# A change to a kernel

A Trainium2 kernel in raw Bass for eight cores. Each change is traced through the code before it is run; then its result is given, and at the end why.

## The inputs

From the reference program:

~~~python
kernel_name = 'mk_metaformer_d1_conv_nhwc512_r4_8652d1'
~~~

The reference program's inputs, by name, type and shape, before any split over the cores:

~~~text
x: float32 [32, 56, 56, 128]
L0_conv_w1: float32 [1, 1, 128, 64]
L0_conv_g1: float32 [64]
L0_conv_b1: float32 [64]
L0_conv_m1: float32 [64]
L0_conv_v1: float32 [64]
L0_conv_w2: float32 [3, 3, 2, 64]
L0_conv_g2: float32 [64]
L0_conv_b2: float32 [64]
L0_conv_m2: float32 [64]
L0_conv_v2: float32 [64]
L0_conv_w3: float32 [1, 1, 64, 128]
L0_conv_g3: float32 [128]
L0_conv_b3: float32 [128]
L0_conv_m3: float32 [128]
L0_conv_v3: float32 [128]
L0_ffn_Wa: float32 [3, 40, 40]
L0_ffn_ba: float32 [3, 40]
L0_ffn_Ws: float32 [3, 40, 40]
L0_ffn_bs: float32 [3, 40]
~~~

## The kernel

This version passes the check below. Parts that the changes do not touch are left out, as marked.

~~~python
from contextlib import ExitStack
import numpy as np
import concourse.bass as bass
from concourse import mybir
F32 = mybir.dt.float32
BF16 = mybir.dt.bfloat16
ALU = mybir.AluOpType
ACT = mybir.ActivationFunctionType
AX_X = mybir.AxisListType.X
P = 128
CORES = 8
BATCH_ALL, HEIGHT, WIDTH, C = 32, 56, 56, 128
BATCH = BATCH_ALL // CORES
CM = 64
HALF = CM // 2
PAIRS = BATCH // 2
NJ, NQ = 7, 8
NPAIR = (NJ + 1) // 2
NK, NO = 4, 2
RING = HEIGHT // (NK * NO)
GROUPS = PAIRS * RING
NT = NJ * P
NH = NT // NO
WPAD = 2
WROW = NJ * NQ * 2
WSLOT = WPAD + WROW
WLEN = RING * NK * WSLOT + 2 * WPAD
WIN_ROWS = (1, 2, 0, 3)
GE = 40
UNITS = 3
U0 = GE + 1
U1 = GE + 2
FW = 32
FB = UNITS * FW
NB = 3
NOUT = 6
YROWS = 32
YSTEP = 11
NIBBLE = 16
BN_EPS = 0.001
LN1_EPS, LN2_EPS = 1e-6, 1e-5
ROUND = float(2 ** 23)
BIG = float(2 ** 100)
F_NIB, F_HI, F_MID, F_LO, F_ONE, F_OFF = 0, 9, 15, 19, 21, 24
BEHIND = 5
ACT_TILES, ACT_FIRST, FIRST = 3, 2, 5
BASE_TILES, LAST_TILES, LAST = 1, 0, 4
LAST_FREE = 3
FIRST_TILES = 4
WARM = 7
KEEP_WARM = 5
STEPS = GROUPS + 12
FILLED, DRAINS, LAST_ROWS, LAST_CONV = 6, 14, 17, 19
N_VAR = 1
N_LN = N_VAR + 4
N_RS = 3
N_FEAT = 17
F_READ = 5
N_PICK = 2
N_POST = 8
K_ID, K_W16, K_IOTA, K_EPS, K_NHALF, K_PART = 0, 128, 176, 192, 206, 207
K_END = K_PART + 3
E_BN = K_END
E_W1 = E_BN + 4 * 4
EARLY = E_W1 + CM
# ... lines 66 to 70 left out
LATE = L_L2 + (2 * NB - 1) * YROWS
def build(nc, x, early, late, out):
    ctx = ExitStack()
    with ctx:
        def sb(name, shape, dt=F32):
            return ctx.enter_context(nc.sbuf_tensor(name, shape, dt))
        def sem(name):
            return ctx.enter_context(nc.semaphore(name))
# ... lines 79 to 86 left out
        l1_sb = late_sb[0:UNITS * U0, L_L1:L_L2].rearrange("p (s n) -> p s n", s=2)
# ... lines 88 to 109 left out
        o_sb = sb("o_sb", [P, RING, NJ, C])
# ... lines 111 to 113 left out
        rs_sb = sb("rs_sb", [P, RING, 4, 2 * NJ])
# ... lines 115 to 131 left out
        h0_sb = sb("h0_sb", [UNITS * U0, 3, 4 * P])
        h1_sb = sb("h1_sb", [UNITS * U1, 5 * P])
        yt_sb = sb("yt_sb", [NB * YROWS, P])
        both = sb("both", [P, 2, NJ, 3, 2])
# ... lines 136 to 141 left out
        pt = ctx.enter_context(nc.psum_tensor("pt", [P, 1024], F32))
        p3 = ctx.enter_context(nc.psum_tensor("p3", [P, 1024], F32))
        p1 = ctx.enter_context(nc.psum_tensor("p1", [P, 512], F32))
        p2 = ctx.enter_context(nc.psum_tensor("p2", [P, 512], F32))
        ph0 = ctx.enter_context(nc.psum_tensor("ph0", [P, 512], F32))
        pm = ctx.enter_context(nc.psum_tensor("pm", [P, 512], F32))
        ph1 = pm
        pyt = p1[0:NB * YROWS, 0:P]
        py = pt[:, NT:NT + NB * YROWS]
        early_loaded = sem("early_loaded")
# ... lines 152 to 165 left out
        rs_steps = sem("rs_steps")
# ... lines 167 to 175 left out
        feat_steps = sem("feat_steps")
# ... lines 177 to 180 left out
        h1_psum = sem("h1_psum")
        h1_ready = sem("h1_ready")
        yt_psum = sem("yt_psum")
        yt_ready = sem("yt_ready")
        y_psum = sem("y_psum")
        base_ready = sem("base_ready")
        base_act_ready = sem("base_act_ready")
        z_act_ready = sem("z_act_ready")
        pick_steps = sem("pick_steps")
        post_steps = sem("post_steps")
        BN3_DIAG = 3
        CONV3_SETUP = BN3_DIAG + 1 + 2 * NO
        N_SETUP = CONV3_SETUP + 9 + UNITS + 2
        N_BN = 5
        N_CLEARED = 7
        BN_SCALE1, BN_SCALE2, BN_SCALE3 = 0, 2, 3
        def at(g, count, stage, *part):
            if 0 <= g < count:
                stage(g, *part)
        def base_tiles(g):
            return LAST_TILES if g >= GROUPS - LAST else BASE_TILES
        def act_tiles(g):
            return ACT_FIRST if 1 <= g < FIRST else ACT_TILES
        def feature_rows(g):
            return (p2 if g >= GROUPS - LAST_FREE else ph0)[0:FB, 0:NB * P // 2].bitcast(BF16)
        def layer0_bank(g, c):
            if c == 2 and g == GROUPS - 1:
                return p3[:, 0:512]
            return p3[:, 512:1024] if c == 1 and g >= GROUPS - LAST_FREE else ph0
        def layer1_rows(g, c):
            if c == 2 and g == GROUPS - 1:
                return p2[0:UNITS * U1, 2 * P:3 * P]
            first, n = ((0, 2 * P), (2 * P, 2 * P), (0, P))[c]
            return ph1[0:UNITS * U1, first:first + n]
        with nc.Block() as block:
            @block.sync
            def _(sp):
                def load(g):
                    pair, v = divmod(g, RING)
                    if g >= RING:
                        sp.wait_ge(x1_steps, 2 * (g - RING + 1))
                    if g == 0:
                        sp.dma_start(x_sb[:, v, 0:FIRST_TILES].rearrange("p j c -> p (j c)"), x[g, :, 0:C * FIRST_TILES]).then_inc(x_begun, 16)
                        sp.dma_start(x_sb[:, v, FIRST_TILES:NJ].rearrange("p j c -> p (j c)"), x[g, :, C * FIRST_TILES:NT]).then_inc(x_loaded[v], 16)
                        return
                    if g == 1:
                        sp.wait_ge(x_begun, 16)
                    elif g < 5:
                        sp.wait_ge(x_loaded[g - 2], 16)
                    if g == 4:
                        sp.dma_start(late_sb[:], late).then_inc(late_loaded, 16)
                    sp.dma_start(x_sb[:, v].rearrange("p j c -> p (j c)"), x[g]).then_inc(x_loaded[v], 16)
                def copy_rows(g):
                    pair, v = divmod(g, RING)
                    sp.wait_ge(win_ready, 2 * g + 2)
                    k = NK * v
                    n = NK - 1 if v == RING - 1 else NK
                    sp.dma_start(win[CM:CM + HALF, :, WSLOT * (k + 1):WSLOT * (k + 1 + n)],
                                 win[HALF:CM, :, WSLOT * k:WSLOT * (k + n)]).then_inc(rows_copied[v], 16)
                    n = 1 if v == 0 else 0
                    sp.dma_start(win[CM + HALF:P, :, WSLOT * (k - 1 + n):WSLOT * (k + NK - 1)],
                                 win[0:HALF, :, WSLOT * (k + n):WSLOT * (k + NK)]).then_inc(rows_copied[v], 16)
                def store(g):
                    pair, v = divmod(g, RING)
                    sp.wait_ge(post_steps, N_POST * (g + 1))
                    sp.dma_start(out[g], o_sb[:, v].rearrange("p j c -> p (j c)")).then_inc(out_stored[v], 16)
                for step in range(STEPS):
                    if step < FILLED:
                        at(step, GROUPS, load)
                        at(step - 4, GROUPS, copy_rows)
                    elif step < DRAINS:
                        at(step, GROUPS, load)
                        at(step - 4, GROUPS, copy_rows)
                        at(step - 11, GROUPS, store)
                    else:
                        at(step - 4, GROUPS, copy_rows)
                        at(step - 11, GROUPS, store)
                for v in range(RING):
                    sp.wait_ge(out_stored[v], 16 * PAIRS)
            @block.tensor
            def _(pe):
                def warm_up(_):
                    for n in range(WARM):
                        nc.tensor.matmul(pm[:].rearrange("p (n c) -> p n c", c=P), ones[:], ones[:, None, :].to_broadcast([P, 4, P]),
                                         start=True, stop=True)
                def keep_warm(_):
                    nc.tensor.matmul(pm[:, 0:2 * P].rearrange("p (n c) -> p n c", c=P), ones[:], ones[:, None, :].to_broadcast([P, 2, P]),
                                     start=True, stop=True)
# ... lines 269 to 271 left out
                def spread_conv3(_):
                    pe.wait_ge(setup_steps, BN3_DIAG)
                    nc.tensor.matmul(p3[:, 0:2 * C], ones[:], diag[:], start=True, stop=True).then_inc(bn3_psum, 1)
                def transpose(g):
                    v = g % RING
                    pe.wait_ge(z_ready, g + 1)
                    pe.wait_ge(z_act_ready, g + 1)
                    if g >= 1:
                        pe.wait_ge(zt_ready, g)
                    shown = g - 8
                    if shown >= 0:
                        pe.wait_ge(pick_steps, N_PICK * shown + 1)
                    for j in range(NJ):
                        last = nc.tensor.transpose(pt[:, P * j:P * j + P], z_sb[:, v, j], ident)
                    last.then_inc(zt_psum, 1)
                def conv1(g):
                    v = g % RING
                    pe.wait_ge(zt_ready, g + 1)
                    if g >= 1:
                        pe.wait_ge(win_ready, 2 * g)
                    shown = min(g - 7, GROUPS - 1)
                    if shown >= 0:
                        pe.wait_ge(yt_ready, shown + 1)
                    for h in range(2):
                        for o in range(NO):
# ... lines 297 to 300 left out
                    last.then_inc(c1_psum, 1)
                def conv2(g, dx):
                    pair, v = divmod(g, RING)
                    if dx == 0:
# ... lines 305 to 323 left out
                def conv3(g):
                    v = g % RING
                    pe.wait_ge(h2_ready, 2 * (g + 1))
                    if g == 0:
                        pe.wait_ge(setup_steps, CONV3_SETUP)
                    if g >= 1:
                        pe.wait_ge(x1_steps, 2 * g - 1)
                    for j in range(NJ):
                        for o in range(NO):
                            last = nc.tensor.matmul(p3[CM * o:CM * o + CM, P * j:P * j + P], h2_sb[:, j, o], w3_sb[:, o],
                                                    start=True, stop=True)
                    last.then_inc(c3_psum, 1)
# ... lines 336 to 348 left out
                def cols(c):
                    return (0, 2 * P) if c < 2 else (2 * P, P)
                def layer0(g, c):
                    v = g % RING
                    if c == 0:
# ... lines 354 to 365 left out
                    last.then_inc(h0_psum, 1)
                def layer1(g, c):
                    if c == 0 and g >= 1:
                        pe.wait_ge(h1_ready, 2 * g)
                    if c == 2 and g < GROUPS - 1:
                        pe.wait_ge(h1_ready, 2 * g + 1)
                    pe.wait_ge(h0_ready, 3 * g + c + 1)
                    lo, n = cols(c)
                    for p in range(2):
                        last = nc.tensor.matmul(layer1_rows(g, c), l1_sb[:, p], h0_sb[:, c, n * p:n * p + n],
                                                start=(p == 0), stop=(p == 1))
                    last.then_inc(h1_psum, 1)
                def layer2(g):
                    v = g % RING
                    pe.wait_ge(h1_ready, 2 * g + 2)
                    if g >= 1:
                        pe.wait_ge(yt_ready, g)
                    newest = min(g + 6, GROUPS - 1)
                    if newest >= 0:
                        pe.wait_ge(win_ready, 2 * (newest + 1))
                    for c, b in ((0, 0), (0, 1), (2, 2), (1, 0), (1, 1)):
                        w = l2_sb[:, 2 * b + (c if b < 2 else 0)]
                        last = nc.tensor.matmul(pyt[YROWS * b:YROWS * (b + 1)], w, h1_sb[:, 2 * P * c + P * (b % 2):2 * P * c + P * (b % 2) + P],
                                                start=(c != 1), stop=(c != 0), skip_group_check=True)
                    last.then_inc(yt_psum, 1)
                def outputs(g):
                    v = g % RING
                    pe.wait_ge(yt_ready, g + 1)
                    if g >= 1:
                        pe.wait_ge(pick_steps, N_PICK * (g - 1) + 1)
                    t = min(g + 7, GROUPS - 1)
                    if t >= 0:
                        pe.wait_ge(zt_ready, t + 1)
                    nc.tensor.transpose(py, yt_sb[:], ident[0:NB * YROWS, 0:NB * YROWS]).then_inc(y_psum, 1)
                for step in range(STEPS):
                    if step < FILLED:
# ... lines 402 to 406 left out
                        at(step - 2, KEEP_WARM, keep_warm)
                        at(step - 2, GROUPS, conv1)
                        at(step - 5, GROUPS, conv3)
                    elif step < LAST_ROWS:
                        if step > FILLED:
                            at(step - 3, GROUPS, conv1)
                        at(step - 5, GROUPS, conv2, 0)
                        at(step - 8, GROUPS, features)
                        at(step - 9, GROUPS, layer1, 2)
                        at(step - 10, GROUPS, outputs)
                        at(step - 5, GROUPS, conv2, 1)
                        at(step - 5, GROUPS, conv2, -1)
                        at(step - 9, GROUPS, layer2)
                        at(step - 8, GROUPS, layer0, 0)
                        at(step - 2, GROUPS, transpose)
                        at(step - 8, GROUPS, layer1, 0)
                        at(step - 8, GROUPS, layer0, 1)
                        at(step - 2, KEEP_WARM, keep_warm)
                        at(step - 5, GROUPS, conv3)
                        at(step - 8, GROUPS, layer0, 2)
                        at(step - 8, GROUPS, layer1, 1)
                    elif step < LAST_CONV + 1:
                        at(step - 8, GROUPS, features)
                        at(step - 3, GROUPS, conv1)
                        at(step - 5, GROUPS, conv2, 0)
                        at(step - 10, GROUPS, outputs)
                        at(step - 9, GROUPS, layer1, 2)
                        at(step - 8, GROUPS, layer0, 0)
                        at(step - 5, GROUPS, conv2, 1)
                        at(step - 2, GROUPS, transpose)
                        at(step - 5, GROUPS, conv2, -1)
                        at(step - 9, GROUPS, layer2)
                        at(step - 8, GROUPS, layer0, 1)
                        at(step - 8, GROUPS, layer1, 0)
                        at(step - 5, GROUPS, conv3)
                        at(step - 8, GROUPS, layer0, 2)
                        at(step - 8, GROUPS, layer1, 1)
                    else:
                        if step == LAST_CONV + 1:
                            at(step - 10, GROUPS, outputs)
                        at(step - 8, GROUPS, features)
                        at(step - 9, GROUPS, layer1, 2)
                        at(step - 8, GROUPS, layer0, 0)
                        at(step - 8, GROUPS, layer0, 1)
                        if step > LAST_CONV + 1:
                            at(step - 8, GROUPS, layer0, 2)
                            at(step - 10, GROUPS, outputs)
                        at(step - 9, GROUPS, layer2)
                        at(step - 8, GROUPS, layer1, 0)
                        if step == LAST_CONV + 1:
                            at(step - 8, GROUPS, layer0, 2)
                        at(step - 8, GROUPS, layer1, 1)
            @block.scalar
            def _(act):
                act.dma_start(early_sb[:], early).then_inc(early_loaded, 16)
                act.wait_ge(warm_ready, 1)
                nc.scalar.activation(warm[:], warm[:], ACT.Sqrt)
                def zt_out(g):
                    v = g % RING
                    act.wait_ge(zt_psum, g + 1)
                    if g >= RING:
                        act.wait_ge(c1_psum, g - RING + 1)
                    nc.scalar.copy(zt_sb[:, v].rearrange("p j t -> p (j t)"), pt[:, 0:NT]).then_inc(zt_ready, 1)
                def win_out(g, h):
                    v = g % RING
                    if h == 0:
                        act.wait_ge(c1_psum, g + 1)
                        if g == 0:
                            act.wait_ge(bn_folded, N_BN)
                            act.wait_ge(rings_cleared, N_CLEARED)
                        if g >= RING - 1:
                            act.wait_ge(c2_psum, g - RING + 2)
                    block = slice(CM * h, CM * h + CM)
                    dst = win[0:CM, h, WSLOT * NK * v:WSLOT * NK * (v + 1)].rearrange("p (k a) -> p k a", a=WSLOT)[:, :, WPAD:]
                    nc.scalar.activation(dst, p1[block, 0:NH].rearrange("p (a k) -> p k a", k=NK), ACT.Relu,
                                         scale=bn_scale[block, BN_SCALE1 + h:BN_SCALE1 + h + 1],
                                         bias=bn_bias[block, BN_SCALE1 + h:BN_SCALE1 + h + 1]).then_inc(win_ready, 1)
                def h2_out(g, o):
                    v = g % RING
                    if o == 0:
                        act.wait_ge(c2_psum, g + 1)
                        if g >= 1:
                            act.wait_ge(c3_psum, g)
                    rows = slice(CM * o, CM * o + CM)
                    nc.scalar.activation(h2_sb[rows, :, o].rearrange("p j (a k) -> p j a k", k=NK),
                                         p2[rows, 0:NH].rearrange("p (k j a) -> p j a k", k=NK, j=NJ), ACT.Relu,
                                         scale=bn_scale[rows, BN_SCALE2:BN_SCALE2 + 1],
                                         bias=bn_bias[rows, BN_SCALE2:BN_SCALE2 + 1]).then_inc(h2_ready, 1)
                def normalise_act(g, part):
                    v = g % RING
                    if part == 0:
                        act.wait_ge(rs_steps, N_RS * (g + 1))
                        if g >= RING:
                            act.wait_ge(x1_steps, 2 * (g - RING + 1))
                    for j in range(1) if part == 0 else range(1, act_tiles(g)):
                        last = nc.scalar.activation(z_sb[:, v, j], x_sb[:, v, j], ACT.Identity,
                                                    scale=rs_sb[:, v, 0, j:j + 1], bias=rs_sb[:, v, 1, j:j + 1])
                    if part == 1:
                        last.then_inc(z_act_ready, 1)
                def base_act(g, part):
                    v = g % RING
                    w = (v + BEHIND) % RING
                    if part == 0 and base_tiles(g) > 0:
                        act.wait_ge(rs_steps, N_RS * (g + BEHIND + 1))
                        act.wait_ge(feat_steps, N_FEAT * g + F_READ)
                    half = (base_tiles(g) + 1) // 2
                    for j in range(half) if part == 0 else range(half, base_tiles(g)):
                        nc.scalar.activation(o_sb[:, v, j], o_sb[:, v, j], ACT.Identity,
                                             scale=rs_sb[:, w, 2, NJ + j:NJ + j + 1],
                                             bias=rs_sb[:, w, 1, NJ + j:NJ + j + 1]).then_inc(base_act_ready, 1)
                def ft_out(g):
                    v = g % RING
                    act.wait_ge(ft_psum, g + 1)
                    if g >= 2:
                        act.wait_ge(h0_psum, 3 * (g - 1))
                    nc.scalar.copy(ft_sb[:, g % 2], feature_rows(g)).then_inc(ft_ready, 1)
                def h0_out(g, c):
                    v = g % RING
                    n = 4 * P if c < 2 else 2 * P
                    act.wait_ge(h0_psum, 3 * g + c + 1)
                    if g >= 1:
                        act.wait_ge(h1_psum, 3 * (g - 1) + c + 1)
                    nc.scalar.activation(h0_sb[:, c, 0:n], layer0_bank(g, c)[0:UNITS * U0, 0:n], ACT.Relu).then_inc(h0_ready, 1)
                def h1_out(g, part):
                    lo, n = ((0, 4 * P), (4 * P, P))[part]
                    act.wait_ge(h1_psum, 3 * g + 2 + part)
                    if g >= 1:
                        act.wait_ge(yt_psum, g)
                    nc.scalar.activation(h1_sb[:, lo:lo + n], layer1_rows(g, 2) if part == 1 else ph1[0:UNITS * U1, 0:n], ACT.Relu).then_inc(h1_ready, 1)
                def yt_out(g):
                    v = g % RING
                    act.wait_ge(yt_psum, g + 1)
                    if g >= 1:
                        act.wait_ge(y_psum, g)
                    nc.scalar.copy(yt_sb[:], pyt).then_inc(yt_ready, 1)
                def roots(n):
                    w = n % RING
                    act.wait_ge(ln_steps, N_LN * n + N_VAR)
                    nc.scalar.activation(std[:], veps[:, w], ACT.Sqrt).then_inc(std_ready, 1)
                for step in range(STEPS):
# ... lines 547 to 552 left out
                        at(step - 2, GROUPS, zt_out)
                        at(step - 5, GROUPS, h2_out, 0)
                        at(step - 5, GROUPS, h2_out, 1)
                    elif step < LAST_ROWS:
                        at(step - 2, GROUPS, normalise_act, 0)
                        at(step - 9, GROUPS, h1_out, 0)
                        at(step - 2, GROUPS, normalise_act, 1)
                        at(step - 8, GROUPS, ft_out)
                        at(step - 3, GROUPS, win_out, 0)
                        at(step - 9, GROUPS, h1_out, 1)
                        at(step - 3, GROUPS, win_out, 1)
                        at(step - 5, GROUPS, h2_out, 0)
                        at(step - 8, GROUPS, h0_out, 0)
                        at(step - 5, GROUPS, h2_out, 1)
                        at(step - 2, GROUPS, zt_out)
                        at(step - 1, GROUPS + BEHIND, roots)
                        at(step - 9, GROUPS, yt_out)
                        at(step - 8, GROUPS, base_act, 0)
                        at(step - 8, GROUPS, base_act, 1)
                        at(step - 8, GROUPS, h0_out, 1)
                        at(step - 8, GROUPS, h0_out, 2)
                    else:
                        at(step - 3, GROUPS, win_out, 0)
                        at(step - 8, GROUPS, base_act, 0)
                        at(step - 8, GROUPS, base_act, 1)
                        at(step - 9, GROUPS, h1_out, 0)
                        at(step - 8, GROUPS, ft_out)
                        at(step - 2, GROUPS, normalise_act, 0)
                        at(step - 2, GROUPS, normalise_act, 1)
                        at(step - 9, GROUPS, h1_out, 1)
                        at(step - 8, GROUPS, h0_out, 0)
                        at(step - 3, GROUPS, win_out, 1)
                        at(step - 5, GROUPS, h2_out, 0)
                        at(step - 5, GROUPS, h2_out, 1)
                        at(step - 2, GROUPS, zt_out)
                        at(step - 1, GROUPS + BEHIND, roots)
                        at(step - 8, GROUPS, h0_out, 1)
                        at(step - 9, GROUPS, yt_out)
                        at(step - 8, GROUPS, h0_out, 2)
            @block.gpsimd
            def _(pool):
                nc.gpsimd.memset(ones[:], 1.0).then_inc(rings_cleared, 1)
# ... lines 595 to 612 left out
                def scales(n):
                    w = n % RING
                    pool.wait_ge(ln_steps, N_LN * (n + 1))
                    nc.gpsimd.tensor_scalar(rs_sb[:, w, 3].rearrange("p (n j) -> p n j", n=2), stats[:, w, :, 0:NJ, 1], -1.0, 1.0,
                                            ALU.mult, ALU.mult).then_inc(rs_steps, 1)
                    nc.gpsimd.tensor_scalar(rs_sb[:, w, 2], rs_sb[:, w, 0], 1.0, 1.0, ALU.mult, ALU.add).then_inc(rs_steps, 1)
                    pool.wait_ge(rs_steps, N_RS * n + 1)
                    nc.gpsimd.tensor_tensor(rs_sb[:, w, 1], rs_sb[:, w, 0], rs_sb[:, w, 3], ALU.mult).then_inc(rs_steps, 1)
                def base_pool(g, part):
                    v = g % RING
                    w = (v + BEHIND) % RING
                    if part == 0:
                        pool.wait_ge(rs_steps, N_RS * (g + BEHIND + 1))
                        pool.wait_ge(feat_steps, N_FEAT * g + F_READ)
                    first = base_tiles(g)
                    half = (first + NJ) // 2
                    for j in range(first, half) if part == 0 else range(half, NJ):
                        last = nc.gpsimd.tensor_scalar(o_sb[:, v, j], o_sb[:, v, j], rs_sb[:, w, 2, NJ + j:NJ + j + 1],
                                                       rs_sb[:, w, 1, NJ + j:NJ + j + 1], ALU.mult, ALU.add)
                    if part == 1:
                        last.then_inc(base_ready, 1)
                def normalise(g):
                    v = g % RING
                    pool.wait_ge(rs_steps, N_RS * (g + 1))
                    if g >= RING:
                        pool.wait_ge(x1_steps, 2 * (g - RING + 1))
                    pool.nop(nofuse=True)
                    for j in range(act_tiles(g), NJ):
                        last = nc.gpsimd.tensor_scalar(z_sb[:, v, j], x_sb[:, v, j], rs_sb[:, v, 0, j:j + 1],
                                                       rs_sb[:, v, 1, j:j + 1], ALU.mult, ALU.add)
                    last.then_inc(z_ready, 1)
# ... lines 644 to 668 left out
            def _(dve):
# ... lines 670 to 672 left out
                def fold_conv3(_):
                    dve.wait_ge(bn_folded, N_BN)
                    nc.vector.tensor_scalar(diag[:, 0:C], ident, bn_scale[:, BN_SCALE3:BN_SCALE3 + 1], None, ALU.mult).then_inc(setup_steps, 1)
                    nc.vector.tensor_scalar(diag[:, C:2 * C], ident, bn_bias[:, BN_SCALE3:BN_SCALE3 + 1], None, ALU.mult).then_inc(setup_steps, 1)
                def split_conv3(_):
                    k = BN3_DIAG
                    dve.wait_ge(late_loaded, 16)
                    dve.wait_ge(rings_cleared, N_CLEARED)
                    dve.wait_ge(bn3_psum, 1)
                    nc.vector.tensor_tensor(w3_sb[:], w3_raw[:, None, :].to_broadcast([P, NO, C]),
                                            p3[:, None, 0:C].to_broadcast([P, NO, C]), ALU.mult).then_inc(setup_steps, 1)
                    dve.wait_ge(setup_steps, k + 1)
                    for o in range(NO):
                        row = CM * (1 - o)
                        nc.vector.tensor_copy(w3_sb[row:row + 1, o], p3[row:row + 1, C:2 * C]).then_inc(setup_steps, 1)
                        nc.vector.memset(h2_sb[row:row + 1, :, o], 1.0).then_inc(setup_steps, 1)
# ... lines 689 to 718 left out
                def pair_of(tiles, i):
                    if 2 * i + 1 < NJ:
                        return tiles[:, 2 * i:2 * i + 2].rearrange("p t c -> p c t")
                    return tiles[:, 2 * i, :, None].to_broadcast([P, C, 2])
                def stats1(g, i):
                    pair, v = divmod(g, RING)
                    if g == 0 and i == 0:
                        dve.wait_ge(x_begun, 16)
                    if i == (FIRST_TILES // 2 if g == 0 else 0):
                        dve.wait_ge(x_loaded[v], 16 * (pair + 1))
                    last = nc.vector.bn_stats(stats[:, v, 0, 2 * i:2 * i + 2].rearrange("p t s -> p (t s)"), pair_of(x_sb[:, v], i))
                    if i == NPAIR - 1:
                        last.then_inc(stats1_taken, 1)
                def stats2(g, i):
                    v = g % RING
                    if i == 0:
                        dve.wait_ge(x1_steps, 2 * (g + 1))
                    last = nc.vector.bn_stats(stats[:, (v + BEHIND) % RING, 1, 2 * i:2 * i + 2].rearrange("p t s -> p (t s)"),
                                              pair_of(o_sb[:, v], i))
                    if i == NPAIR - 1:
                        last.then_inc(stats2_taken, 1)
                def moments(n):
                    w = n % RING
                    if n == 0:
                        dve.wait_ge(early_loaded, 16)
                    dve.wait_ge(stats1_taken, min(n, GROUPS - 1) + 1)
                    if n >= BEHIND:
                        dve.wait_ge(stats2_taken, n - BEHIND + 1)
                    if n >= RING:
                        dve.wait_ge(z_ready, n - RING + 1)
                        dve.wait_ge(z_act_ready, n - RING + 1)
                    nc.vector.scalar_tensor_tensor(veps[:, w].rearrange("p (n j) -> p n j", n=2), stats[:, w, :, 0:NJ, 2], 1.0 / C,
                                                   eps.rearrange("p (n j) -> p n j", n=2), ALU.mult, ALU.add).then_inc(ln_steps, 1)
                def inverse(n, part):
# ... lines 753 to 763 left out
                    else:
                        dve.wait_ge(ln_steps, k + 3)
                        old = n - RING - BEHIND
                        if old >= 0:
                            dve.wait_ge(base_ready, old + 1)
                            dve.wait_ge(base_act_ready, sum(base_tiles(n) for n in range(old + 1)))
                        nc.vector.scalar_tensor_tensor(rs_sb[:, w, 0], near_one[:], 1.5, inv[:], ALU.add, ALU.mult).then_inc(ln_steps, 1)
                def residual(g, part):
                    pair, v = divmod(g, RING)
                    z = z_sb[:, v].rearrange("p j c -> p (j c)")
                    if part == 0:
                        dve.wait_ge(c3_psum, g + 1)
                        nc.vector.tensor_tensor(z, p3[:, 0:NT], z, ALU.add).then_inc(x1_steps, 1)
                    else:
                        dve.wait_ge(x1_steps, 2 * g + 1)
                        if g >= RING:
                            dve.wait_ge(out_stored[v], 16 * pair)
                        nc.vector.scalar_tensor_tensor(o_sb[:, v].rearrange("p j c -> p (j c)"), z, 0.0, x_sb[:, v].rearrange("p j c -> p (j c)"),
                                                       ALU.max, ALU.add).then_inc(x1_steps, 1)
# ... lines 783 to 788 left out
                    def spread(ap, n):
                        return ap[:, :, :, None].to_broadcast([P, NJ, ap.shape[2], n])
                    def each(ap, n):
                        return ap[:, :, None].to_broadcast([P, NJ, n])
# ... lines 793 to 840 left out
                def post(g, part):
# ... lines 842 to 867 left out
                    elif part in (6, 7):
                        n, lo = ((0, 32), (1, 36))[part - 6]
                        dve.wait_ge(post_steps, k + part - 1)
                        if part == 6:
                            dve.wait_ge(base_ready, g + 1)
                            dve.wait_ge(base_act_ready, sum(base_tiles(n) for n in range(g + 1)))
                        o = o_sb[:, v, :, lo:lo + NIBBLE]
                        nc.vector.scalar_tensor_tensor(o, hot[:, :, n], 2.0, o, ALU.mult, ALU.add).then_inc(post_steps, 1)
                    else:
# ... lines 877 to 1028 left out
def _constants():
    k = np.zeros((P, K_END), np.float32)
    k[:, K_ID:K_ID + P] = np.eye(P)
    k[:, K_W16:K_W16 + 48] = np.tile(np.arange(-16, 0), 3)
    k[:, K_IOTA:K_IOTA + 16] = np.arange(1, 17)
    k[:, K_EPS:K_EPS + NJ] = LN1_EPS
    k[:, K_EPS + NJ:K_EPS + 2 * NJ] = LN2_EPS
    k[:, K_NHALF] = -0.5
    for row, part in _feature_parts():
        for t in range(UNITS):
            k[FW * t + row, K_PART + part] = 1.0
    return k
def _feature_parts():
    rows = [(F_NIB + 3 * a + n, n) for a in range(3) for n in range(3)]
    rows += [(F_HI + 3 * a + n, n) for a in range(2) for n in range(3)]
    rows += [(F_MID + 2 * a + n, n) for a in range(2) for n in range(2)]
    rows += [(F_LO + a, 0) for a in range(2)]
    rows += [(F_ONE + n, n) for n in range(3)]
    rows += [(F_OFF + a, 0) for a in range(2)]
    return rows
# ... lines 1049 to 1066 left out
def _place(inputs):
    f = {n.replace("L0_conv_", "").replace("L0_ffn_", ""): np.asarray(a) for n, a in inputs.items()}
    W, bias = (f["Wa"], f["Ws"]), (f["ba"], f["bs"])
    bn = np.zeros((P, 4, 4), np.float32)
    for n, part in enumerate("gbmv"):
        p1, p2, p3 = f[part + "1"], f[part + "2"], f[part + "3"]
        bn[:, n, 0] = np.tile(p1[:HALF], 4)
        bn[:, n, 1] = np.tile(p1[HALF:], 4)
        bn[:, n, 2] = np.tile(p2, 2)
# ... lines 1076 to 1084 left out
    l0 = np.tile(_layer0(W, bias).transpose(2, 0, 1, 3), (UNITS, 1, 1, 1))
# ... lines 1086 to 1092 left out
        def head(t, m, row, which):
            l2[t, :GE, m, row] = W[p][2][which]
            l2[t, GE + p, m, row] = bias[p][2][which]
        last = GE - 1
# ... lines 1097 to 1109 left out
    for first, part in ((0, _constants()), (E_BN, bn), (E_W1, f["w1"].reshape(C, CM))):
        early[:, first:first + part.size // P] = part.reshape(P, -1)
    w3 = np.tile(f["w3"].reshape(CM, C), (NO, 1))
    for first, rows, part in ((L_V2, P, v2), (L_W3, P, w3), (L_L0, FB, l0), (L_L1, UNITS * U0, l1), (L_L2, UNITS * U1, l2)):
        late[:rows, first:first + part.size // rows] = part.reshape(rows, -1)
    return {"early": early, "late": late}
IMAGE_DIMS = (PAIRS, 2, RING, NK, NO, NJ, NQ, C)
GROUP_ORDER = (0, 2, 4, 6, 1, 3, 5, 7)
def _to_groups(images):
    return np.ascontiguousarray(images.reshape(IMAGE_DIMS).transpose(GROUP_ORDER)).reshape(GROUPS, P, NT)
def _from_groups(groups):
    dims = [IMAGE_DIMS[d] for d in GROUP_ORDER]
    return groups.reshape(dims).transpose(np.argsort(GROUP_ORDER)).reshape(BATCH, HEIGHT, WIDTH, C)
def kernel(**inputs):
    import concourse.bacc as bacc
    from concourse.bass_utils import run_bass_kernel_spmd as run
    nc = bacc.Bacc("TRN2", target_bir_lowering=False, num_devices=CORES)
    weights = {f"{n}_dram": a for n, a in _place({n: a for n, a in inputs.items() if n != "x"}).items()}
    x = np.asarray(inputs["x"]).reshape(CORES, BATCH, HEIGHT, WIDTH, C)
    per_core = [{"x_dram": _to_groups(x[core]), **weights} for core in range(CORES)]
    args = [nc.dram_tensor(n, a.shape, mybir.dt.from_np(a.dtype), kind="ExternalInput").ap() for n, a in per_core[0].items()]
    args.append(nc.dram_tensor("out_dram", (GROUPS, P, NT), F32, kind="ExternalOutput").ap())
    build(nc, *args)
    results = run(nc, per_core, core_ids=list(range(CORES))).results
    return np.concatenate([_from_groups(r["out_dram"]) for r in results], axis=0)
~~~

## The check

Each version is built for the chip and then run in the instruction-level simulator with its race detector on. The run must end, and the outputs must be finite and agree with the reference within bounds. A version can fail by a data race, a semaphore race, a deadlock, NaN or inf, wrong values, a read of memory that it has not written, or a refusal by the build. The simulator fills memory that was never written with NaN and refuses most reads of bytes that still belong to an earlier tile. The race detector takes semaphore waits and drains, with what follows from them, as order. Queue order serves between TensorE's matmuls and transposes, except in the row-tile case below; on another engine it does not order a compute instruction's write after an earlier compute instruction's read, whatever the distance. It also counts as data races, when nothing orders them, two engines on one PSUM bank and 32-partition quadrant, reads included; two matmuls from different row tiles of one tiling mode into one bank and quadrant; and two Pool instructions in which different Q7 cores both read or both write the same 16 partitions, the cores being counted from each operand's start partition. A wait on an engine's compute instruction covers its earlier compute instructions. Most reads of SBUF or PSUM bytes last written under another tensor's name are refused, padding included.

## Change 1, to the kernel above

~~~diff
--- before.py
+++ after.py
@@ -34,6 +34,7 @@
 FB = UNITS * FW
 NB = 3
 NOUT = 6
+H1_COL = (0, 3 * P, 2 * P)
 YROWS = 32
 YSTEP = 11
 NIBBLE = 16
@@ -44,13 +45,12 @@
 F_NIB, F_HI, F_MID, F_LO, F_ONE, F_OFF = 0, 9, 15, 19, 21, 24
 BEHIND = 5
 ACT_TILES, ACT_FIRST, FIRST = 3, 2, 5
-BASE_TILES, LAST_TILES, LAST = 1, 0, 4
 LAST_FREE = 3
 FIRST_TILES = 4
 WARM = 7
 KEEP_WARM = 5
 STEPS = GROUPS + 12
-FILLED, DRAINS, LAST_ROWS, LAST_CONV = 6, 14, 17, 19
+FILLED, DRAINS, LAST_CONV = 6, 14, 19
 N_VAR = 1
 N_LN = N_VAR + 4
 N_RS = 3
@@ -184,7 +184,6 @@
         yt_ready = sem("yt_ready")
         y_psum = sem("y_psum")
         base_ready = sem("base_ready")
-        base_act_ready = sem("base_act_ready")
         z_act_ready = sem("z_act_ready")
         pick_steps = sem("pick_steps")
         post_steps = sem("post_steps")
@@ -197,8 +196,6 @@
         def at(g, count, stage, *part):
             if 0 <= g < count:
                 stage(g, *part)
-        def base_tiles(g):
-            return LAST_TILES if g >= GROUPS - LAST else BASE_TILES
         def act_tiles(g):
             return ACT_FIRST if 1 <= g < FIRST else ACT_TILES
         def feature_rows(g):
@@ -207,10 +204,8 @@
             if c == 2 and g == GROUPS - 1:
                 return p3[:, 0:512]
             return p3[:, 512:1024] if c == 1 and g >= GROUPS - LAST_FREE else ph0
-        def layer1_rows(g, c):
-            if c == 2 and g == GROUPS - 1:
-                return p2[0:UNITS * U1, 2 * P:3 * P]
-            first, n = ((0, 2 * P), (2 * P, 2 * P), (0, P))[c]
+        def layer1_rows(c):
+            first, n = ((0, 2 * P), (2 * P, 2 * P), (P, P))[c]
             return ph1[0:UNITS * U1, first:first + n]
         with nc.Block() as block:
             @block.sync
@@ -367,12 +362,12 @@
                 def layer1(g, c):
                     if c == 0 and g >= 1:
                         pe.wait_ge(h1_ready, 2 * g)
-                    if c == 2 and g < GROUPS - 1:
+                    if c == 2:
                         pe.wait_ge(h1_ready, 2 * g + 1)
                     pe.wait_ge(h0_ready, 3 * g + c + 1)
                     lo, n = cols(c)
                     for p in range(2):
-                        last = nc.tensor.matmul(layer1_rows(g, c), l1_sb[:, p], h0_sb[:, c, n * p:n * p + n],
+                        last = nc.tensor.matmul(layer1_rows(c), l1_sb[:, p], h0_sb[:, c, n * p:n * p + n],
                                                 start=(p == 0), stop=(p == 1))
                     last.then_inc(h1_psum, 1)
                 def layer2(g):
@@ -385,7 +380,7 @@
                         pe.wait_ge(win_ready, 2 * (newest + 1))
                     for c, b in ((0, 0), (0, 1), (2, 2), (1, 0), (1, 1)):
                         w = l2_sb[:, 2 * b + (c if b < 2 else 0)]
-                        last = nc.tensor.matmul(pyt[YROWS * b:YROWS * (b + 1)], w, h1_sb[:, 2 * P * c + P * (b % 2):2 * P * c + P * (b % 2) + P],
+                        last = nc.tensor.matmul(pyt[YROWS * b:YROWS * (b + 1)], w, h1_sb[:, H1_COL[c] + P * (b % 2):H1_COL[c] + P * (b % 2) + P],
                                                 start=(c != 1), stop=(c != 0), skip_group_check=True)
                     last.then_inc(yt_psum, 1)
                 def outputs(g):
@@ -407,55 +402,37 @@
                         at(step - 2, KEEP_WARM, keep_warm)
                         at(step - 2, GROUPS, conv1)
                         at(step - 5, GROUPS, conv3)
-                    elif step < LAST_ROWS:
+                    elif step < LAST_CONV:
                         if step > FILLED:
                             at(step - 3, GROUPS, conv1)
                         at(step - 5, GROUPS, conv2, 0)
-                        at(step - 8, GROUPS, features)
-                        at(step - 9, GROUPS, layer1, 2)
-                        at(step - 10, GROUPS, outputs)
                         at(step - 5, GROUPS, conv2, 1)
                         at(step - 5, GROUPS, conv2, -1)
                         at(step - 9, GROUPS, layer2)
+                        at(step - 8, GROUPS, features)
+                        at(step - 2, GROUPS, transpose)
                         at(step - 8, GROUPS, layer0, 0)
-                        at(step - 2, GROUPS, transpose)
-                        at(step - 8, GROUPS, layer1, 0)
-                        at(step - 8, GROUPS, layer0, 1)
                         at(step - 2, KEEP_WARM, keep_warm)
                         at(step - 5, GROUPS, conv3)
+                        at(step - 9, GROUPS, outputs)
+                        at(step - 8, GROUPS, layer0, 1)
+                        at(step - 8, GROUPS, layer1, 0)
                         at(step - 8, GROUPS, layer0, 2)
                         at(step - 8, GROUPS, layer1, 1)
-                    elif step < LAST_CONV + 1:
+                        at(step - 8, GROUPS, layer1, 2)
+                    else:
+                        at(step - 9, GROUPS, layer2)
                         at(step - 8, GROUPS, features)
-                        at(step - 3, GROUPS, conv1)
-                        at(step - 5, GROUPS, conv2, 0)
-                        at(step - 10, GROUPS, outputs)
-                        at(step - 9, GROUPS, layer1, 2)
-                        at(step - 8, GROUPS, layer0, 0)
-                        at(step - 5, GROUPS, conv2, 1)
-                        at(step - 2, GROUPS, transpose)
-                        at(step - 5, GROUPS, conv2, -1)
-                        at(step - 9, GROUPS, layer2)
-                        at(step - 8, GROUPS, layer0, 1)
-                        at(step - 8, GROUPS, layer1, 0)
-                        at(step - 5, GROUPS, conv3)
-                        at(step - 8, GROUPS, layer0, 2)
-                        at(step - 8, GROUPS, layer1, 1)
-                    else:
-                        if step == LAST_CONV + 1:
-                            at(step - 10, GROUPS, outputs)
-                        at(step - 8, GROUPS, features)
-                        at(step - 9, GROUPS, layer1, 2)
                         at(step - 8, GROUPS, layer0, 0)
                         at(step - 8, GROUPS, layer0, 1)
-                        if step > LAST_CONV + 1:
+                        if step == GROUPS + 7:
                             at(step - 8, GROUPS, layer0, 2)
-                            at(step - 10, GROUPS, outputs)
-                        at(step - 9, GROUPS, layer2)
                         at(step - 8, GROUPS, layer1, 0)
-                        if step == LAST_CONV + 1:
+                        if step < GROUPS + 7:
                             at(step - 8, GROUPS, layer0, 2)
                         at(step - 8, GROUPS, layer1, 1)
+                        at(step - 8, GROUPS, layer1, 2)
+                        at(step - 9, GROUPS, outputs)
             @block.scalar
             def _(act):
                 act.dma_start(early_sb[:], early).then_inc(early_loaded, 16)
@@ -482,7 +459,6 @@
                                          scale=bn_scale[block, BN_SCALE1 + h:BN_SCALE1 + h + 1],
                                          bias=bn_bias[block, BN_SCALE1 + h:BN_SCALE1 + h + 1]).then_inc(win_ready, 1)
                 def h2_out(g, o):
-                    v = g % RING
                     if o == 0:
                         act.wait_ge(c2_psum, g + 1)
                         if g >= 1:
@@ -498,22 +474,11 @@
                         act.wait_ge(rs_steps, N_RS * (g + 1))
                         if g >= RING:
                             act.wait_ge(x1_steps, 2 * (g - RING + 1))
-                    for j in range(1) if part == 0 else range(1, act_tiles(g)):
+                    for j in range(act_tiles(g) - 1) if part == 0 else range(act_tiles(g) - 1, act_tiles(g)):
                         last = nc.scalar.activation(z_sb[:, v, j], x_sb[:, v, j], ACT.Identity,
                                                     scale=rs_sb[:, v, 0, j:j + 1], bias=rs_sb[:, v, 1, j:j + 1])
                     if part == 1:
                         last.then_inc(z_act_ready, 1)
-                def base_act(g, part):
-                    v = g % RING
-                    w = (v + BEHIND) % RING
-                    if part == 0 and base_tiles(g) > 0:
-                        act.wait_ge(rs_steps, N_RS * (g + BEHIND + 1))
-                        act.wait_ge(feat_steps, N_FEAT * g + F_READ)
-                    half = (base_tiles(g) + 1) // 2
-                    for j in range(half) if part == 0 else range(half, base_tiles(g)):
-                        nc.scalar.activation(o_sb[:, v, j], o_sb[:, v, j], ACT.Identity,
-                                             scale=rs_sb[:, w, 2, NJ + j:NJ + j + 1],
-                                             bias=rs_sb[:, w, 1, NJ + j:NJ + j + 1]).then_inc(base_act_ready, 1)
                 def ft_out(g):
                     v = g % RING
                     act.wait_ge(ft_psum, g + 1)
@@ -528,11 +493,11 @@
                         act.wait_ge(h1_psum, 3 * (g - 1) + c + 1)
                     nc.scalar.activation(h0_sb[:, c, 0:n], layer0_bank(g, c)[0:UNITS * U0, 0:n], ACT.Relu).then_inc(h0_ready, 1)
                 def h1_out(g, part):
-                    lo, n = ((0, 4 * P), (4 * P, P))[part]
-                    act.wait_ge(h1_psum, 3 * g + 2 + part)
+                    lo, n, first = ((0, 2 * P, 0), (2 * P, 3 * P, P))[part]
+                    act.wait_ge(h1_psum, 3 * g + (1, 3)[part])
                     if g >= 1:
                         act.wait_ge(yt_psum, g)
-                    nc.scalar.activation(h1_sb[:, lo:lo + n], layer1_rows(g, 2) if part == 1 else ph1[0:UNITS * U1, 0:n], ACT.Relu).then_inc(h1_ready, 1)
+                    nc.scalar.activation(h1_sb[:, lo:lo + n], ph1[0:UNITS * U1, first:first + n], ACT.Relu).then_inc(h1_ready, 1)
                 def yt_out(g):
                     v = g % RING
                     act.wait_ge(yt_psum, g + 1)
@@ -553,42 +518,36 @@
                         at(step - 2, GROUPS, zt_out)
                         at(step - 5, GROUPS, h2_out, 0)
                         at(step - 5, GROUPS, h2_out, 1)
-                    elif step < LAST_ROWS:
-                        at(step - 2, GROUPS, normalise_act, 0)
-                        at(step - 9, GROUPS, h1_out, 0)
+                    elif step < LAST_CONV:
+                        if step == FILLED:
+                            at(step - 2, GROUPS, normalise_act, 0)
+                        at(step - 3, GROUPS, win_out, 0)
+                        at(step - 3, GROUPS, win_out, 1)
                         at(step - 2, GROUPS, normalise_act, 1)
+                        at(step - 5, GROUPS, h2_out, 0)
                         at(step - 8, GROUPS, ft_out)
-                        at(step - 3, GROUPS, win_out, 0)
-                        at(step - 9, GROUPS, h1_out, 1)
-                        at(step - 3, GROUPS, win_out, 1)
-                        at(step - 5, GROUPS, h2_out, 0)
+                        at(step - 5, GROUPS, h2_out, 1)
                         at(step - 8, GROUPS, h0_out, 0)
-                        at(step - 5, GROUPS, h2_out, 1)
                         at(step - 2, GROUPS, zt_out)
-                        at(step - 1, GROUPS + BEHIND, roots)
                         at(step - 9, GROUPS, yt_out)
-                        at(step - 8, GROUPS, base_act, 0)
-                        at(step - 8, GROUPS, base_act, 1)
-                        at(step - 8, GROUPS, h0_out, 1)
-                        at(step - 8, GROUPS, h0_out, 2)
-                    else:
-                        at(step - 3, GROUPS, win_out, 0)
-                        at(step - 8, GROUPS, base_act, 0)
-                        at(step - 8, GROUPS, base_act, 1)
-                        at(step - 9, GROUPS, h1_out, 0)
-                        at(step - 8, GROUPS, ft_out)
-                        at(step - 2, GROUPS, normalise_act, 0)
-                        at(step - 2, GROUPS, normalise_act, 1)
-                        at(step - 9, GROUPS, h1_out, 1)
-                        at(step - 8, GROUPS, h0_out, 0)
-                        at(step - 3, GROUPS, win_out, 1)
-                        at(step - 5, GROUPS, h2_out, 0)
-                        at(step - 5, GROUPS, h2_out, 1)
-                        at(step - 2, GROUPS, zt_out)
                         at(step - 1, GROUPS + BEHIND, roots)
                         at(step - 8, GROUPS, h0_out, 1)
+                        at(step - 8, GROUPS, h1_out, 0)
+                        at(step - 8, GROUPS, h0_out, 2)
+                        at(step - 1, GROUPS, normalise_act, 0)
+                        at(step - 8, GROUPS, h1_out, 1)
+                    else:
                         at(step - 9, GROUPS, yt_out)
-                        at(step - 8, GROUPS, h0_out, 2)
+                        at(step - 8, GROUPS, ft_out)
+                        at(step - 8, GROUPS, h0_out, 0)
+                        at(step - 8, GROUPS, h0_out, 1)
+                        at(step - 1, GROUPS + BEHIND, roots)
+                        if step == GROUPS + 7:
+                            at(step - 8, GROUPS, h0_out, 2)
+                        at(step - 8, GROUPS, h1_out, 0)
+                        if step < GROUPS + 7:
+                            at(step - 8, GROUPS, h0_out, 2)
+                        at(step - 8, GROUPS, h1_out, 1)
             @block.gpsimd
             def _(pool):
                 nc.gpsimd.memset(ones[:], 1.0).then_inc(rings_cleared, 1)
@@ -624,9 +583,8 @@
                     if part == 0:
                         pool.wait_ge(rs_steps, N_RS * (g + BEHIND + 1))
                         pool.wait_ge(feat_steps, N_FEAT * g + F_READ)
-                    first = base_tiles(g)
-                    half = (first + NJ) // 2
-                    for j in range(first, half) if part == 0 else range(half, NJ):
+                    half = NJ // 2
+                    for j in range(half) if part == 0 else range(half, NJ):
                         last = nc.gpsimd.tensor_scalar(o_sb[:, v, j], o_sb[:, v, j], rs_sb[:, w, 2, NJ + j:NJ + j + 1],
                                                        rs_sb[:, w, 1, NJ + j:NJ + j + 1], ALU.mult, ALU.add)
                     if part == 1:
@@ -766,7 +724,6 @@
                         old = n - RING - BEHIND
                         if old >= 0:
                             dve.wait_ge(base_ready, old + 1)
-                            dve.wait_ge(base_act_ready, sum(base_tiles(n) for n in range(old + 1)))
                         nc.vector.scalar_tensor_tensor(rs_sb[:, w, 0], near_one[:], 1.5, inv[:], ALU.add, ALU.mult).then_inc(ln_steps, 1)
                 def residual(g, part):
                     pair, v = divmod(g, RING)
@@ -870,7 +827,6 @@
                         dve.wait_ge(post_steps, k + part - 1)
                         if part == 6:
                             dve.wait_ge(base_ready, g + 1)
-                            dve.wait_ge(base_act_ready, sum(base_tiles(n) for n in range(g + 1)))
                         o = o_sb[:, v, :, lo:lo + NIBBLE]
                         nc.vector.scalar_tensor_tensor(o, hot[:, :, n], 2.0, o, ALU.mult, ALU.add).then_inc(post_steps, 1)
                     else:
~~~

### Trace

1. Diff by hunk, no judgement yet.
 - `H1_COL = (0, 3 * P, 2 * P)` is new; the constants `BASE_TILES, LAST_TILES, LAST` and `LAST_ROWS` go, as do `base_act_ready` and `base_tiles`.
 - `layer1_rows(c)`: c=0 takes pm columns 0:2P, c=1 2P:4P, c=2 P:2P, for every group (the p2 case for the last group goes).
 - `layer1`: the c==2 wait on `h1_ready` becomes unconditional.
 - `layer2`: reads `h1_sb` at `H1_COL[c]`.
 - PE step loop: two branches after FILLED instead of three; layer1 c=2 moves into its group's own step; outputs moves to step-9.
 - `h2_out`: an unused `v` is dropped.
 - `normalise_act`: the parts split as n-1 and 1 tiles.
 - `base_act` is removed.
 - `h1_out`: part 0 copies pm 0:2P after `h1_psum` 3g+1; part 1 copies pm P:4P to `h1_sb` 2P:5P after 3g+3.
 - ACT step loop is reordered.
 - `base_pool` covers all 7 tiles; the two DVE waits on `base_act_ready` go.

2. Constants. BATCH=4, PAIRS=2, RING=7, GROUPS=14, STEPS=26. The main branch runs steps 6 to 18, the tail 19 to 25. conv3(13) falls at step 18, conv1(13) at 16 and transpose(13) at 15, so nothing of the conv chain is lost to the tail. features, layer0 and layer1 of group 13 fall at step 21, layer2(13) and outputs(13) at 22. Every group gets each stage once.

3. Do the h1 columns still match? layer1 c=0 puts two P blocks at pm 0:2P, and part 0 copies them to `h1_sb` 0:2P; `H1_COL[0]`=0. Part 1 copies pm P:4P to `h1_sb` 2P:5P, so c=2 (pm P:2P) lands at 2P and c=1 (pm 2P:4P) at 3P:5P. `H1_COL` gives 2P for c=2 with b=2 (b%2=0) and 3P, 4P for c=1 with b=0, 1. The values agree and all 5P columns are written.

4. layer1 c=2 overwrites pm P:2P, which part 0 reads. `pe.wait_ge(h1_ready, 2 * g + 1)` is now unconditional and is met by h1_out(g,0), so this overwrite is ordered. For the next group, layer1(g,0) waits for `h1_ready` 2g, which is h1_out(g-1,1).

5. Does part 0 collide with layer1 c=1? Take g=0, step 8. The PE order is `layer0, 1`, `layer1, 0`, `layer0, 2`, `layer1, 1`, `layer1, 2`. The ACT order is `h0_out, 1`, `h1_out, 0`, `h0_out, 2`.
 - h1_out(0,0) waits `h1_psum` 3g+(1,3)[0] = 1, met by layer1(0,0) alone, plus nothing else at g=0. It then reads pm 0:256 on 126 partitions, all four quadrants.
 - layer1(0,1) writes pm 256:512 on the same 126 partitions. One bank holds 512 fp32, so pm is a single bank.
 - layer1(0,1) waits `h0_ready` 3·0+1+1 = 2. The increments come from h0_out(0,0) and h0_out(0,1), and the second stands before h1_out(0,0) on ACT. A value of 2 says nothing about h1_out(0,0).
 - In the other direction, h1_out(0,0) does not wait for layer1(0,1): its count 1 stops short of 2. Before the change the wait was 3g+2, which did cover c=1.

6. Could the stage between, layer0(0,2), carry the missing order? Its body is partly left out, but the diff does not alter it. In the passing version layer0(g,2) stood ahead of layer1(g,1) on PE, while h1_out(g,0) waited for `h1_psum` 3g+2, hence for layer1(g,1). A wait there for `h1_ready` 2g+1 would have closed a cycle, so none can be there. A wait on `h0_ready` up to 3g+2 is met before h1_out(g,0); a wait on 3g+3 would be circular, since h0_out(g,2) needs layer0(g,2). Nothing orders the pair.

7. Does it matter that the columns differ (0:256 against 256:512)? The Trainium skill's page on PSUM states that two engines on one bank and quadrant at once raise a collision whether bytes coincide or not, a TensorE write against a ScalarE read included. The check counts this pair as a data race too. In time the two are close: after h0_out(0,1), ACT proceeds to h1_out(0,0) while PE needs only layer0(0,2) before layer1(0,1).

8. Middle and last trips. At g=5, step 13: h1_out(5,0) waits 16, layer1(5,1) waits `h0_ready` 17, from h0_out(5,1); the same gap. At g=13, step 21, layer0(13,2) precedes layer1(13,0) and h0_out(13,2) precedes h1_out(13,0); layer1(13,1) needs `h0_ready` 41, again from h0_out(13,1), still without h1_out(13,0). The pair is open in every group.

9. Would a deadlock come before it? outputs(s-9) waits `yt_ready` s-8 from yt_out(s-9); the ACT stages ahead of yt_out in step s need conv1, conv2, features, transpose and layer0(·,0), all earlier on PE. outputs also wants `zt_ready` s-1, from zt_out(s-2), ahead of yt_out. layer2(s-9) wants `win_ready` 2(s-2), from win_out(s-3), which needs conv1 of the same step. layer1(g,2) needs h1_out(g,0) and then h0_out(g,2), whose PE producers are earlier. No cycle appears in the printed lines.

10. normalise_act(s-1,0) waits `rs_steps` 3s. Its roots(s-1) is earlier on ACT in the same step. At step 6, `if step == FILLED` supplies part 0 of group 4, and step 7 finds part 0 of group 5 already issued; `act_tiles` is at least 2, so both parts have a tile. The order on Pool and DVE that produces `rs_steps` is partly left out, so no fault is claimed there.

11. Base on Pool: halves 0:3 and 3:7 cover seven tiles, the last increments `base_ready`, and a wait on it covers the earlier ones. `post` part 6 and `inverse` keep `base_ready`, so the removed ACT semaphore leaves no reader unguarded in the printed lines.

12. Weighing: the column map and the loops hold, while h1_out(g,0) reading pm against layer1(g,1) writing pm has no order in either direction from g=0 on, on every schedule. The forecast is a data race by PSUM bank conflict, met first at step 8.

Verdict before the run: it fails with a data race (chance of passing: 4 in 100).

### Result

The version failed with a data race.

~~~text
PsumBankConflict: PSUM bank conflict (core 0): Activation READ(pm) and the earlier PE WRITE(pm) both use PSUM bank 7, partitions 0-31, and nothing orders them: the earlier instruction is PE instruction #203 and engine Activation is only synchronized with PE instructions through #199.
Prior Instruction I-422 :  PE Matmult out=[dt.float32@pm_set+256:[[512, 126], [1, 256]]] in=[dt.float32@h0_sb_set+768:[[1536, 123], [1, 256]], dt.float32@late_sb_set+802:[[1088, 123], [1, 126]]] start_tensor_calc=False stop_tensor_calc=True tile_size=(128, 128) tile_position=(0, 0)  update:S[h1_psum]++1
Current Instruction I-1475 : ACT Activation wait:S[h1_psum]>=1 out=[dt.float32@h1_sb_set:[[640, 126], [1, 256]]] in=[dt.float32@pm_set:[[512, 126], [1, 256]], 0, 1, 0] func=ActivationFunctionType.Relu  update:S[h1_ready]++1
~~~

## Trying a fix

Step 5 found it: PE write I-422 at `pm_set+256` is layer1(0,1), while ACT I-1475, h1_out(0,0), waits only `S[h1_psum]>=1` and reads bank 7. Part 0 must count layer1(g,1) too, 3g+2; the changed wait is the place, since delaying layer1(g,1) would need new PE waits.

~~~diff
--- before.py
+++ after.py
@@ -495,5 +495,5 @@
                 def h1_out(g, part):
                     lo, n, first = ((0, 2 * P, 0), (2 * P, 3 * P, P))[part]
-                    act.wait_ge(h1_psum, 3 * g + (1, 3)[part])
+                    act.wait_ge(h1_psum, 3 * g + 2 + part)
                     if g >= 1:
                         act.wait_ge(yt_psum, g)
~~~

Part 0 now waits 3g+2, so its read follows layer1(g,1); the next write of pm, layer1(g,2), waits `h1_ready` 2g+1. Part 1 still waits 3g+3. No cycle appears: layer1(g,1) needs only h0_out(g,1), ahead of h1_out(g,0) on ACT, provided the left-out waits of layer0(g,2) ask for nothing later. The remaining risk is a second fault in the reordered loops whose DVE and Pool schedules are not printed. Chance of passing: 85 in 100.

The patched version passed the check.

The run confirms that waiting for 3g+2 orders the pair and that no second fault shows; the patched version was not run on a chip. It cures the fault and gives up the overlap of part 0's copy with layer0(g, 2), except in group 13, and with layer1(g, 1). "would need new PE waits" is false: moving the printed wait from `if c == 2:` to c == 1 would order the pair, though untested.

## Why change 1 failed

The deciding rule, stated by the message and by the Trainium skill's page on PSUM, is that bank and quadrant count, not columns. Before the change, `3 * g + 2 + part` made part 0 wait for layer1(g, 1) as well. The fault could also show on a chip: that page reports error 1004 and wrong data in colliding reads when such accesses coincide.

The trace in hindsight. The forecast was right. Step 5 decided it by setting count 1 in h1_out(0, 0) against `h0_ready` 2 in layer1(0, 1); step 7 added the bank rule. Recounted: the second matmul of c=1 (p=1, n=256) reads h0_sb at 1·512+256=768, as in `h0_sb_set+768`; group 13 waits for 3·13+1+1=41. Step 6 rested on the left-out body of layer0; the message, which calls the PE write the earlier instruction and finds ACT synchronized with PE only through #199, settles that doubt. Steps 9 and 10, on deadlock and the `rs_steps` order, rest partly on left-out lines; the failing run did not settle them, but the patched version ran to its end with the same loop order and no race, which bears them out.

To carry over. When a change lets an evacuation of PSUM start after fewer matmuls, check whether any matmul now outside the wait writes the same bank and a quadrant that the copy reads, even at other columns, and if so whether anything else orders the two, in either direction.
